# A change to a kernel

A Trainium2 kernel in Tile for eight cores. Each change is traced through the code before it is run; then its result is given, and at the end why.

## The inputs

From the reference program:

~~~python
kernel_name = 'mk_prb_d1_jaxref_r4_488456'
_drawn_inputs = setup_float32
def setup_float32(seed: int=0):
    np.random.seed(seed)
    _w = jnp.asarray
    def _L0_attn_setup():
        import jax, jax.numpy as jnp
        import numpy as np
        B, L, D = (4, 1024, 256)
        LN_EPS = 1e-05
        SCAN_EPS = 1e-08
        key = jax.random.key(0)
        ks = jax.random.split(key, 5)
        s = 1.0 / np.sqrt(D)
        return {'X': jax.random.normal(ks[0], (B, L, D), dtype=jnp.float32), 'Wa': jax.random.normal(ks[1], (D, D), dtype=jnp.float32) * s, 'ba': jnp.zeros((D,), dtype=jnp.float32), 'Wb': jax.random.normal(ks[2], (D, D), dtype=jnp.float32) * s, 'bb': jnp.zeros((D,), dtype=jnp.float32), 'Wc': jax.random.normal(ks[3], (D, D), dtype=jnp.float32) * s, 'bc': jnp.zeros((D,), dtype=jnp.float32), 'gamma': jnp.ones((D,), dtype=jnp.float32), 'beta': jnp.zeros((D,), dtype=jnp.float32), 'h0': jax.random.normal(ks[4], (1, D), dtype=jnp.float32)}
    _L0_attn_in = _L0_attn_setup()
    def _L0_ffn_setup():
        import jax, jax.numpy as jnp
        import numpy as np
        EMB = 256
        FF = 4 * EMB
        def _ternary(w):
            scale = jnp.maximum(jnp.mean(jnp.abs(w)), 1e-08)
            w_t = jnp.clip(jnp.round(w / scale), -1.0, 1.0)
            return w + jax.lax.stop_gradient(w_t - w)
        key = jax.random.key(0)
        kx, k1, k2, kb1, kb2 = jax.random.split(key, 5)
        x = jax.random.normal(kx, (4, 512, EMB), dtype=jnp.float32)
        lim1 = 1.0 / np.sqrt(EMB)
        lim2 = 1.0 / np.sqrt(FF)
        W1 = jax.random.uniform(k1, (FF, EMB), jnp.float32, -lim1, lim1)
        b1 = jax.random.uniform(kb1, (FF,), jnp.float32, -lim1, lim1)
        W2 = jax.random.uniform(k2, (EMB, FF), jnp.float32, -lim2, lim2)
        b2 = jax.random.uniform(kb2, (EMB,), jnp.float32, -lim2, lim2)
        return {'x': x, 'W1': W1, 'b1': b1, 'W2': W2, 'b2': b2}
    _L0_ffn_in = _L0_ffn_setup()
    _d = {'L0_attn_X': _L0_attn_in['X'], 'L0_attn_Wa': _L0_attn_in['Wa'], 'L0_attn_ba': _L0_attn_in['ba'], 'L0_attn_Wb': _L0_attn_in['Wb'], 'L0_attn_bb': _L0_attn_in['bb'], 'L0_attn_Wc': _L0_attn_in['Wc'], 'L0_attn_bc': _L0_attn_in['bc'], 'L0_attn_gamma': _L0_attn_in['gamma'], 'L0_attn_beta': _L0_attn_in['beta'], 'L0_attn_h0': _L0_attn_in['h0'], 'L0_ffn_W1': _L0_ffn_in['W1'], 'L0_ffn_b1': _L0_ffn_in['b1'], 'L0_ffn_W2': _L0_ffn_in['W2'], 'L0_ffn_b2': _L0_ffn_in['b2']}
    _x0 = _d['L0_attn_X']
    _d['L0_attn_X'] = jax.random.normal(jax.random.fold_in(jax.random.key(0), 1), (4, 1024, 256), dtype=_x0.dtype)
    del _x0
    return _d
def setup_float32(seed=0):
    import zlib
    import numpy as np
    out = dict(_drawn_inputs(seed))
    spreads = {'L0_attn_ba': (0.0, 0.8),
     'L0_attn_bb': (0.0, 2.0),
     'L0_attn_bc': (0.0, 2.0),
     'L0_attn_gamma': (1.0, 0.6),
     'L0_attn_beta': (0.0, 0.8)}
    factors = {'L0_attn_Wa': 8.0,
     'L0_attn_Wb': 8.0,
     'L0_attn_Wc': 8.0,
     'L0_attn_h0': 39.373,
     'L0_ffn_b1': 24.272,
     'L0_ffn_b2': 64.0}
    for name, (base, spread) in spreads.items():
        noise = np.random.default_rng([zlib.crc32(name.encode()), seed]).standard_normal(out[name].shape)
        drawn = base * np.exp(spread * noise) if base else spread * noise
        out[name] = jnp.asarray(drawn.astype(out[name].dtype))
    for name, factor in factors.items():
        out[name] = (out[name] * factor).astype(out[name].dtype)
    return out
def setup_inputs():
    return {k: jnp.asarray(v).astype(jnp.bfloat16) for k, v in setup_float32(0).items()}
~~~

## The kernel

This version passes the check below.

~~~python
import math
import concourse.tile as tile
from concourse import masks, mybir
from concourse.replica_groups import get_cc_xor_peer_info
EPS = 1e-5
SCAN_EPS = 1e-8
HALF_NEG_LN_SCAN_EPS = -0.5 * math.log(SCAN_EPS)
ALL = ("core_a", "core_b", "hbm")
def input_shard_spec():
    return {
        "L0_attn_X": (("core_a", "core_b"), "hbm", None),
        "L0_attn_Wb": (ALL, None),
        "L0_attn_Wc": (ALL, None),
        "L0_ffn_W1": (ALL, None),
        "L0_ffn_W2": (None, ALL),
    }
def kernel(tc, ins, outs):
    nc = tc.nc
    dt = mybir.dt
    bf, f32, u16, i16 = dt.bfloat16, dt.float32, dt.uint16, dt.int16
    A = mybir.AluOpType
    AF = mybir.ActivationFunctionType
    AX = mybir.AxisListType
    ET = mybir.EngineType
    x_in = ins["L0_attn_X"]
    out = outs[0]
    with (
        tc.sbuf_pool(name="sb", bufs=1) as sb,
        tc.psum_pool(name="ps", bufs=1) as ps,
    ):
        every = sb.tile([128, 2, 4, 4, 256], bf, name="every")
        parts = sb.tile([128, 8, 2], f32, name="parts")
        wbc = sb.tile([128, 2, 2, 8, 32], bf, name="wbc")
        wall = [sb.tile([128, 8, 256], bf, name=f"wall{i}") for i in range(2)]
        cin = [sb.tile([128, 1], f32, name=f"cin{e}") for e in range(2)]
        hin = [sb.tile([128, 1], f32, name=f"hin{e}") for e in range(2)]
        remote = [t[:] for t in (every, parts, wbc, *wall, *cin, *hin)]
        with (
            tc.manual_schedule(engines={ET.PE, ET.DVE, ET.Activation, ET.Pool, ET.SP}),
            tc.collective(replica_groups=[list(range(8))], shared_outs=remote, sems=23) as cc,
        ):
            s_part, s_bc = cc.sems[0], cc.sems[1]
            s_w, s_c, s_h, s_out = cc.sems[2:4], cc.sems[4:6], cc.sems[6:8], cc.sems[11:23]
            s_sent, s_mine, s_fin = cc.sems[8:11]
            n_sent = nc.gpsimd.remote_dma_broadcast_local_sem_inc
            def to(arm, xor):
                pi = get_cc_xor_peer_info(arm.logical, xor)
                return dict(pid=pi.peer_pid, routing_id=pi.peer_routing_id, dma_engine_mask=pi.peer_dma_mask)
            def engines_to(arm, xor):
                return bin(get_cc_xor_peer_info(arm.logical, xor).peer_dma_mask).count("1")
            def engines_from(arm, xor):
                return bin(get_cc_xor_peer_info(arm.logical ^ xor, xor).peer_dma_mask).count("1")
            x = sb.tile([128, 4, 256], bf, name="x")
            xr = x_in[0].rearrange("(c p j) d -> c p j d", c=2, p=128)
            nc.sync.dma_start(out=x[:, 0:2, :], in_=xr[0])
            nc.scalar.dma_start(out=x[:, 2:4, :], in_=xr[1])
            wraw = sb.tile([128, 512], bf, name="wraw")
            nc.sync.dma_start(out=wraw[:, 0:256], in_=ins["L0_ffn_W1"][:, :])
            nc.scalar.dma_start(out=wraw[:, 256:512].rearrange("p (t f) -> p t f", t=2), in_=ins["L0_ffn_W2"].rearrange("(t p) f -> p t f", p=128))
            wna = sb.tile([128, 2, 256], bf, name="wna")
            nc.sync.dma_start(out=wna[:], in_=ins["L0_attn_Wa"].rearrange("(t p) d -> p t d", p=128))
            bcraw = sb.tile([64, 256], bf, name="bcraw")
            vA = sb.tile([6, 128], bf, name="vA")
            vB = sb.tile([12, 128], bf, name="vB")
            rows = sb.tile([1, 256], bf, name="rows")
            b2 = sb.tile([128, 256], bf, name="b2")
            def vec(eng, dst, name, row, n):
                src = ins[name]
                src = src[0] if len(src.shape) == 2 else src
                eng.dma_start(out=dst[row : row + n, :], in_=src.rearrange("(r c) -> r c", c=128))
            vec(nc.sync, vA, "L0_attn_gamma", 0, 2)
            vec(nc.sync, vA, "L0_attn_beta", 2, 2)
            vec(nc.sync, vA, "L0_attn_ba", 4, 2)
            nc.sync.dma_start(out=bcraw[0:32, :], in_=ins["L0_attn_Wb"][:, :])
            nc.sync.dma_start(out=bcraw[32:64, :], in_=ins["L0_attn_Wc"][:, :])
            nc.gpsimd.dma_start(out=b2[:], in_=ins["L0_ffn_b2"].rearrange("(o d) -> o d", o=1).broadcast_to([128, 256]))
            onesb = sb.tile([128, 128], bf, name="onesb")
            nc.vector.memset(onesb[:], 1.0)
            ident = sb.tile([128, 128], bf, name="ident")
            masks.make_identity(nc, ident[:])
            mhalf = sb.tile([128, 1], f32, name="mhalf")
            nc.vector.memset(mhalf[:], -0.5)
            ones = sb.tile([128, 128], f32, name="ones")
            nc.vector.memset(ones[:], 1.0)
            zeros = sb.tile([128, 512], f32, name="zeros")
            nc.vector.memset(zeros[:], 0.0)
            junk = sb.tile([128, 1], f32, name="junk")
            nc.scalar.activation(junk[:], mhalf[:], AF.Softplus)
            half = sb.tile([128, 128], bf, name="half")
            nc.gpsimd.tensor_scalar(out=half[:], in0=ident[:], scalar1=0.5, scalar2=None, op0=A.mult)
            cc.wait_entry_barrier(synchronizes=remote)
            nc.sync.dma_start(out=rows[:], in_=ins["L0_attn_bb"].rearrange("(o d) -> o d", o=1))
            vec(nc.sync, vB, "L0_attn_h0", 0, 2)
            vec(nc.sync, vB, "L0_attn_bc", 2, 2)
            vec(nc.sync, vB, "L0_ffn_b1", 4, 8)
            def bank(i, shape, dtype, name):
                return ps.tile(shape, dtype, tag=f"b{i}", bufs=1, name=name)
            warm = bank(5, [128, 512], f32, "warm")
            def keep_warm(n):
                for _ in range(n):
                    nc.tensor.matmul(warm[:], lhsT=onesb[:], rhs=onesb[:, None, :].broadcast_to([128, 4, 128]), start=True, stop=True)
            keep_warm(7)
            st = sb.tile([128, 4, 6], f32, name="st")
            mv = sb.tile([128, 4, 2], f32, name="mv")
            vz = sb.tile([128, 4], f32, name="vz")
            vx = sb.tile([128, 4], f32, name="vx")
            rz = sb.tile([128, 4], f32, name="rz")
            rx = sb.tile([128, 4], f32, name="rx")
            z = [sb.tile([128, 256], bf, name=f"z{j}") for j in range(4)]
            xn = [sb.tile([128, 256], bf, name=f"xn{j}") for j in range(4)]
            r = [sb.tile([128, 2, 256], f32, name=f"r{c}") for c in range(2)]
            xb = [sb.tile([128, 2, 256], f32, name=f"xb{c}") for c in range(2)]
            def add_b2(c):
                for jj in range(2):
                    nc.gpsimd.tensor_tensor(out=xb[c][:, jj, :], in0=x[:, 2 * c + jj, :], in1=b2[:], op=A.add)
            def bn_stats(j):
                nc.vector.bn_stats(out=st[:, j, :], in_=x[:, j, :])
            def bn_aggr(j):
                nc.vector.bn_aggr(out=mv[:, j, :], in_=st[:, j : j + 1, :])
            def rstd_z(g):
                sl = slice(2 * g, 2 * g + 2)
                nc.vector.tensor_scalar(out=vz[:, sl], in0=mv[:, sl, 1], scalar1=1.0 + EPS, scalar2=EPS * EPS, op0=A.mult, op1=A.add)
                nc.gpsimd.tensor_tensor(out=rz[:, sl], in0=vz[:, sl], in1=mhalf[:].broadcast_to([128, 2]), op=A.pow)
            def norm(eng, dst, j, rs):
                eng.tensor_scalar(out=dst[:], in0=x[:, j, :], scalar1=mv[:, j, 0:1], scalar2=rs[:, j : j + 1], op0=A.subtract, op1=A.mult)
            part = sb.tile([128, 2], f32, name="part")
            aw = sb.tile([128, 512], bf, name="aw")
            bn_stats(0)
            bn_stats(1)
            bn_aggr(0)
            bn_aggr(1)
            bn_stats(2)
            rstd_z(0)
            bn_stats(3)
            bn_aggr(2)
            bn_aggr(3)
            rstd_z(1)
            nc.vector.tensor_scalar(out=aw[:].bitcast(u16), in0=wraw[:].bitcast(u16), scalar1=0x7FFF, scalar2=None, op0=A.bitwise_and)
            tw = bank(4, [128, 512], bf, "tw")
            for k in range(4):
                nc.tensor.transpose(tw[:, k * 128 : (k + 1) * 128], wraw[:, k * 128 : (k + 1) * 128], ident[:])
            twa = bank(2, [128, 2, 256], bf, "twa")
            for k in range(2):
                for e in range(2):
                    nc.tensor.transpose(twa[:, k, e * 128 : (e + 1) * 128], wna[:, e, k * 128 : (k + 1) * 128], ident[:])
            sums = bank(3, [128, 4], f32, "sums")
            for i in range(2):
                for k in range(2):
                    nc.tensor.matmul(sums[:, i : i + 1], lhsT=aw[:, (2 * i + k) * 128 : (2 * i + k + 1) * 128], rhs=onesb[:, 0:1], start=k == 0, stop=k == 1)
            waT = sb.tile([128, 2, 256], bf, name="waT")
            nc.scalar.copy(part[:], sums[:, 0:2])
            nc.scalar.copy(waT[:], twa[:])
            tvA = bank(0, [128, 6], bf, "tvA")
            nc.tensor.transpose(tvA[:], vA[:], ident[0:6, 0:6])
            vAT = sb.tile([128, 6], f32, name="vAT")
            keep_warm(1)
            tz = [bank(6 + k, [128, 512], bf, f"tz{k}") for k in range(2)]
            def turn_z(j):
                for k in range(2):
                    nc.tensor.transpose(tz[k][:, j * 128 : (j + 1) * 128], z[j][:, k * 128 : (k + 1) * 128], ident[:])
            nc.vector.tensor_scalar(out=vx[:], in0=mv[:, :, 1], scalar1=EPS, scalar2=None, op0=A.add)
            cc.remote_dma_broadcast_einops(parts[:], part[:], remote_sem=s_part, repeat="R p f -> S p R f", local_sem=s_sent)
            norm(nc.vector, z[0], 0, rz)
            norm(nc.vector, z[1], 1, rz)
            turn_z(0)
            turn_z(1)
            tbc = bank(1, [128, 2, 64], bf, "tbc")
            for k in range(2):
                nc.tensor.transpose(tbc[:, k, :], bcraw[:, k * 128 : (k + 1) * 128], ident[0:64, 0:64])
            mbc = sb.tile([128, 2, 2, 32], bf, name="mbc")
            nc.scalar.copy(mbc[:].rearrange("p k w f -> p k (w f)"), tbc[:])
            nc.gpsimd.tensor_tensor(out=rx[:], in0=vx[:], in1=mhalf[:].broadcast_to([128, 4]), op=A.pow)
            cc.remote_dma_broadcast_einops(wbc[:], mbc[:], remote_sem=s_bc, repeat="R p k w f -> S p k w R f", local_sem=s_sent)
            nc.vector.tensor_copy(vAT[:], tvA[:])
            gam, bet, ba = vAT[:, 0:2], vAT[:, 2:4], vAT[:, 4:6]
            bah = sb.tile([128, 2, 2], f32, name="bah")
            norm(nc.vector, z[2], 2, rz)
            norm(nc.vector, z[3], 3, rz)
            turn_z(2)
            turn_z(3)
            zT = [sb.tile([128, 512], bf, name=f"zT{k}") for k in range(2)]
            tvB = bank(5, [128, 12], bf, "tvB")
            vBT = sb.tile([128, 12], f32, name="vBT")
            h0, bc, b1 = vBT[:, 0:2], vBT[:, 2:4], vBT[:, 4:12]
            cc.wait_inc(s_part, 16, acquire=[parts[:]])
            tot = sb.tile([128, 2], f32, name="tot")
            keep_warm(2)
            def in_order(t):
                return t[:].rearrange("d (c p j) -> d c j p", c=2, j=2)
            def by_tile(t):
                return t[:].rearrange("d (c j p) -> d c j p", c=2, j=2)
            nc.vector.tensor_scalar(out=in_order(zT[0]), in0=by_tile(tz[0]), scalar1=gam[:, 0:1], scalar2=bet[:, 0:1], op0=A.mult, op1=A.add)
            nc.vector.tensor_scalar(out=bah[:, 0, :], in0=ba, scalar1=-1.0, scalar2=None, op0=A.mult)
            nc.vector.tensor_scalar(out=bah[:, 1, :], in0=ba, scalar1=0.5, scalar2=None, op0=A.mult)
            nc.vector.tensor_reduce(out=tot[:], in_=parts[:].rearrange("p r w -> p w r"), op=A.add, axis=AX.X)
            nc.scalar.activation(in_order(zT[1]), by_tile(tz[1]), AF.Identity, bias=bet[:, 1:2], scale=gam[:, 1:2])
            pa = [bank(e, [128, 512], f32, f"pa{e}") for e in range(2)]
            for e in range(2):
                for k in range(2):
                    nc.tensor.matmul(pa[e][:], lhsT=waT[:, k, e * 128 : (e + 1) * 128], rhs=zT[k][:], start=k == 0, stop=k == 1)
                if e == 0:
                    nc.tensor.matmul(sums[:, 2:4], lhsT=ones[:], rhs=tot[:], start=True, stop=True)
            nc.tensor.transpose(tvB[:], vB[:], ident[0:12, 0:12])
            sc = sb.tile([128, 2], f32, name="sc")
            norm(nc.vector, xn[2], 2, rx)
            norm(nc.vector, xn[3], 3, rx)
            nc.vector.tensor_scalar(out=sc[:], in0=sums[:, 2:4], scalar1=1.0 / 262144.0, scalar2=1e-8, op0=A.mult, op1=A.max)
            norm(nc.gpsimd, xn[0], 0, rx)
            norm(nc.gpsimd, xn[1], 1, rx)
            inv = sb.tile([128, 2], f32, name="inv")
            nc.vector.reciprocal(inv[:], sc[:])
            q = [sb.tile([128, 256], i16, name=f"q{i}") for i in range(2)]
            wt = [sb.tile([128, 256], bf, name=f"wt{i}") for i in range(2)]
            def send_w(i):
                cc.remote_dma_broadcast_einops(wall[i][:], wt[i][:], remote_sem=s_w[i], repeat="R p f -> S p R f", local_sem=s_sent)
            def scale_w(i):
                nc.vector.tensor_scalar(out=q[i][:], in0=tw[:, 256 * i : 256 * i + 256], scalar1=inv[:, i : i + 1], scalar2=1.0, op0=A.mult, op1=A.min)
            def clip_w(i):
                nc.vector.tensor_scalar(out=wt[i][:], in0=q[i][:], scalar1=-1.0, scalar2=None, op0=A.max)
            scale_w(0)
            nc.vector.tensor_copy(vBT[:], tvB[:])
            clip_w(0)
            send_w(0)
            cs, sp = [], []
            spsum = sb.tile([128, 2], f32, name="spsum")
            msg = sb.tile([128, 2], f32, name="msg")
            for e in range(2):
                t = sb.tile([128, 512], f32, name=f"sp{e}")
                nc.scalar.activation(t[:], pa[e][:], AF.Softplus, bias=bah[:, 0, e : e + 1], scale=-1.0, accum_out=spsum[:, e : e + 1])
                sp.append(t)
                nc.gpsimd.tensor_scalar(out=msg[:, e : e + 1], in0=spsum[:, e : e + 1], scalar1=-0.5, scalar2=HALF_NEG_LN_SCAN_EPS, op0=A.mult, op1=A.add)
                for arm in tc.SwitchCoreId([ET.Pool], n=128):
                    if arm.logical % 2 == 0:
                        cc.remote_dma(cin[e][:], msg[:, e : e + 1], remote_sem=s_c[e], local_sem=s_mine, **to(arm, 1))
                        cc.wait_inc(s_mine, engines_to(arm, 1), acquire_for_writing=[msg[:, e : e + 1]])
                        nc.gpsimd.memset(cin[e][:], HALF_NEG_LN_SCAN_EPS)
                        nc.gpsimd.tensor_scalar(out=hin[e][:], in0=h0[:, e : e + 1], scalar1=2.0, scalar2=None, op0=A.mult)
                    else:
                        cc.wait_inc(s_c[e], engines_from(arm, 1), acquire=[cin[e][:]])
                        cc.wait_inc(s_h[e], engines_from(arm, 1), acquire=[hin[e][:]])
            nc.scalar.activation(junk[:], mhalf[:], AF.Gelu)
            cc.wait_inc(s_bc, 16, acquire=[wbc[:]])
            onesr = onesb[0:1, None, :].broadcast_to([1, 4, 128])
            def project(w, name, banks, bias, e):
                t = bank(banks[e], [128, 512], f32, f"{name}{e}")
                for k in range(2):
                    nc.tensor.matmul(t[:], lhsT=wbc[:, k, w, 4 * e : 4 * e + 4, :].rearrange("p r f -> p (r f)"), rhs=zT[k][:], start=k == 0, stop=k == 1 and not bias)
                if bias:
                    nc.tensor.matmul(t[:], lhsT=rows[:, e * 128 : (e + 1) * 128], rhs=onesr, start=False, stop=True)
                return t
            pb = [project(0, "pb", (2, 3), True, 0)]
            tx = bank(6, [128, 2, 512], bf, "tx")
            for j in (2, 3, 0, 1):
                for k in range(2):
                    nc.tensor.transpose(tx[:, k, j * 128 : (j + 1) * 128], xn[j][:, k * 128 : (k + 1) * 128], ident[:])
            pb.append(project(0, "pb", (2, 3), True, 1))
            pc = [project(1, "pc", (4, 1), False, 0)]
            xT = sb.tile([128, 2, 512], bf, name="xT")
            for e in range(2):
                c = sb.tile([128, 512], f32, name=f"cs{e}")
                nc.vector.tensor_tensor_scan(c[:], sp[e][:], zeros[:], 0.0, A.add, A.add)
                cs.append(c)
                if e == 0:
                    scale_w(1)
                    clip_w(1)
                    nc.vector.tensor_copy(xT[:], tx[:])
            send_w(1)
            for i in range(2):
                cc.wait_inc(s_w[i], 16, acquire=[wall[i][:]])
            hT = [sb.tile([128, 8, 256], bf, name=f"hT{c}") for c in range(2)]
            acc = {}
            ph = {}
            def alloc_ph(p):
                ph[p] = bank((7, 0, 5, 7, 0, 5, 2, 3)[p], [128, 2, 256], f32, f"ph{p}")
            def ffn1(p):
                c, g = divmod(p, 4)
                if p not in ph:
                    alloc_ph(p)
                for i in range(2):
                    for k in range(2):
                        nc.tensor.matmul(ph[p][:, i, :], lhsT=wall[0][:, 2 * g + i, k * 128 : (k + 1) * 128], rhs=xT[:, k, c * 256 : (c + 1) * 256], start=k == 0, stop=k == 1)
            def gelu(p):
                c, g = divmod(p, 4)
                for i in range(2):
                    f = 2 * g + i
                    nc.scalar.activation(hT[c][:, f, :], ph[p][:, i, :], AF.Gelu, bias=b1[:, f : f + 1])
            def alloc_acc(c):
                if c == 0:
                    t = bank(6, [128, 2, 256], f32, "acc0")
                    acc[0, 0], acc[0, 1] = t[:, 0, :], t[:, 1, :]
                    acc[0] = t
                else:
                    for jj in range(2):
                        acc[1, jj] = bank((7, 0)[jj], [128, 256], f32, f"acc1{jj}")[:]
            def ffn2(p, tiles=(0, 1)):
                c, g = divmod(p, 4)
                if c == 0 and g == 0:
                    alloc_acc(0)
                for i in range(2):
                    for jj in tiles:
                        nc.tensor.matmul(acc[c, jj], lhsT=hT[c][:, 2 * g + i, jj * 128 : (jj + 1) * 128], rhs=wall[1][:, 2 * g + i, :], start=g + i == 0 and (c, jj) != (0, 1), stop=False, skip_group_check=True)
            def add_y(c, tiles=(0, 1)):
                for e in range(2):
                    for jj in tiles:
                        nc.tensor.matmul(acc[c, jj][:, e * 128 : (e + 1) * 128], lhsT=y_sb[e][:, 256 * c : 256 * c + 256].rearrange("d (p j) -> d j p", j=2)[:, jj, :], rhs=half[:], start=False, stop=e == 1, skip_group_check=True)
            a_sb, w_sb, u_sb, h_sb = {}, {}, {}, {}
            def tanh_a(e):
                t = sb.tile([128, 512], f32, name=f"ta{e}")
                nc.scalar.activation(t[:], pa[e][:], AF.Tanh, bias=bah[:, 1, e : e + 1], scale=0.5)
                a_sb[e] = sb.tile([128, 512], f32, name=f"a{e}")
                nc.gpsimd.tensor_scalar(out=a_sb[e][:], in0=t[:], scalar1=0.5, scalar2=0.5, op0=A.mult, op1=A.add)
            def tanh_w(e):
                w_sb[e] = sb.tile([128, 512], f32, name=f"tw{e}")
                nc.scalar.activation(w_sb[e][:], cs[e][:], AF.Tanh, bias=cin[e][:], scale=-0.5)
            def residual(c):
                for jj in range(2):
                    j = 2 * c + jj
                    nc.gpsimd.tensor_tensor(out=r[c][:, jj, :], in0=xb[c][:, jj, :], in1=xn[j][:], op=A.add)
            def scan_h(e):
                u_sb[e] = sb.tile([128, 512], f32, name=f"u{e}")
                nc.vector.scalar_tensor_tensor(out=u_sb[e][:], in0=w_sb[e][:], scalar=1.0, in1=pb[e][:], op0=A.add, op1=A.mult)
                h_sb[e] = sb.tile([128, 512], f32, name=f"h{e}")
                nc.vector.tensor_tensor_scan(h_sb[e][:], a_sb[e][:], u_sb[e][:], hin[e][:], A.mult, A.add)
            def send_h(e):
                for arm in tc.SwitchCoreId([ET.Pool], n=128):
                    if arm.logical % 2 == 0:
                        cc.remote_dma(hin[e][:], h_sb[e][:, 511:512], remote_sem=s_h[e], local_sem=s_mine, **to(arm, 1))
                        if e == 0:
                            cc.wait_inc(s_mine, engines_to(arm, 1), acquire_for_writing=[h_sb[e][:]])
            add_b2(0)
            tanh_a(0)
            tanh_w(0)
            residual(0)
            ffn1(0)
            ffn1(1)
            scan_h(0)
            send_h(0)
            gelu(0)
            tanh_a(1)
            tanh_w(1)
            pcs = sb.tile([128, 512], f32, name="pcs")
            nc.scalar.activation(pcs[:], pc[0][:], AF.Identity, bias=bc[:, 0:1])
            y_sb = [sb.tile([128, 512], bf, name=f"y{e}") for e in range(2)]
            scan_h(1)
            for c in range(2):
                sl = slice(256 * c, 256 * c + 256)
                nc.gpsimd.tensor_tensor(out=y_sb[0][:, sl], in0=pcs[:, sl], in1=h_sb[0][:, sl], op=A.mult)
            send_h(1)
            add_b2(1)
            ffn1(2)
            ffn2(0)
            gelu(1)
            pc.append(project(1, "pc", (4, 1), False, 1))
            for c in range(2):
                sl = slice(256 * c, 256 * c + 256)
                nc.vector.scalar_tensor_tensor(out=y_sb[1][:, sl], in0=pc[1][:, sl], scalar=bc[:, 1:2], in1=h_sb[1][:, sl], op0=A.add, op1=A.mult)
            ffn1(3)
            ffn2(1)
            gelu(2)
            ffn1(4)
            ffn2(2)
            gelu(3)
            ffn1(5)
            ffn2(3)
            residual(1)
            fo = sb.tile([128, 4, 256], bf, name="fo")
            ov = out.rearrange("b (h c p j) d -> h c p b j d", h=2, c=2, p=128)
            pieces = ((0, (0, 1)), (1, (0,)), (1, (1,)))
            def finish(arm, i):
                c, tiles = pieces[i]
                rank = arm.logical % 8
                add_y(c, tiles)
                t0, t1 = tiles[0], tiles[-1] + 1
                sl = slice(2 * c + t0, 2 * c + t1)
                dst = fo[:, sl, :] if rank else every[:, 0, 0, sl, :]
                if c:
                    nc.vector.tensor_tensor(out=dst[:, 0, :], in0=acc[1, t0], in1=r[1][:, t0, :], op=A.add)
                else:
                    nc.vector.tensor_tensor(out=dst, in0=acc[0][:], in1=r[0][:], op=A.add)
                if rank:
                    cc.remote_dma(every[:, rank % 2, rank // 2, sl, :], dst, remote_sem=s_out[4 * i + 2 * (rank % 2) + rank // 4], local_sem=s_fin, **to(arm, rank))
                    cc.wait_inc(s_fin, engines_to(arm, rank), acquire_for_writing=[dst], block_collective=i == 2)
            def store(arm, i, h, bs):
                c, tiles = pieces[i]
                t0, t1 = tiles[0], tiles[-1] + 1
                sl = slice(2 * c + t0, 2 * c + t1)
                bsl = slice(bs[0], bs[-1] + 1)
                n = sum(engines_from(arm, 2 * b + h) for b in bs if 2 * b + h)
                if n:
                    cc.wait_inc(s_out[4 * i + 2 * h + bs[-1] // 2], n, acquire=[every[:, h, b : b + 1, sl, :] for b in bs if 2 * b + h])
                src, dst = every[:, h, bsl, sl, :], ov[h, c][:, bsl, t0:t1, :]
                nc.sync.dma_start(out=dst.rearrange("p b j d -> p b (j d)"), in_=src.rearrange("p b j d -> p b (j d)"))
            near, far = (0, 1), (2, 3)
            gelu(4)
            gelu(5)
            alloc_ph(6)
            alloc_ph(7)
            alloc_acc(1)
            cc.wait_inc(s_sent, 4 * n_sent, acquire_for_writing=[part[:], mbc[:], wt[0][:], wt[1][:]], block_collective=True)
            for arm in tc.SwitchCoreId([ET.PE, ET.DVE, ET.Activation, ET.Pool, ET.SP], n=128):
                rank = arm.logical % 8
                if rank % 2 == 0:
                    finish(arm, 0)
                for p in (6, 7):
                    ffn1(p)
                    gelu(p)
                if rank % 2 == 1:
                    finish(arm, 0)
                for p in range(4, 8):
                    ffn2(p, (0,))
                finish(arm, 1)
                for p in range(4, 8):
                    ffn2(p, (1,))
                if rank % 2 == 0:
                    cc.wait_inc(s_mine, engines_to(arm, 1), acquire_for_writing=[h_sb[1][:]], block_collective=True)
                finish(arm, 2)
                if rank == 0:
                    for i, h, bs in (
                        (0, 0, (0,)), (0, 0, (1,)), (0, 0, far), (0, 1, near), (0, 1, far),
                        (1, 0, near), (1, 1, near), (1, 0, far), (1, 1, far),
                        (2, 0, near), (2, 1, near), (2, 0, far), (2, 1, far),
                    ):
                        store(arm, i, h, bs)
~~~

## The check

Each version is built for the chip and then run in the instruction-level simulator with its race detector on. The run must end, and the outputs must be finite and agree with the reference within bounds. A version can fail by a data race, a semaphore race, a deadlock, NaN or inf, wrong values, a read of memory that it has not written, or a refusal by the build. The simulator fills memory that was never written with NaN and refuses most reads of bytes that still belong to an earlier tile. Tile gives a tile its slot at its first write; tiles of one tag take their slots in the order in which the code first writes them, while other ready work may be reordered; a deadlock over slots is found when the kernel is built.

## Change 1, to the kernel above

~~~diff
--- before.py
+++ after.py
@@ -86,8 +86,6 @@
             nc.vector.memset(zeros[:], 0.0)
             junk = sb.tile([128, 1], f32, name="junk")
             nc.scalar.activation(junk[:], mhalf[:], AF.Softplus)
-            half = sb.tile([128, 128], bf, name="half")
-            nc.gpsimd.tensor_scalar(out=half[:], in0=ident[:], scalar1=0.5, scalar2=None, op0=A.mult)
             cc.wait_entry_barrier(synchronizes=remote)
             nc.sync.dma_start(out=rows[:], in_=ins["L0_attn_bb"].rearrange("(o d) -> o d", o=1))
             vec(nc.sync, vB, "L0_attn_h0", 0, 2)
@@ -125,6 +123,9 @@
                 eng.tensor_scalar(out=dst[:], in0=x[:, j, :], scalar1=mv[:, j, 0:1], scalar2=rs[:, j : j + 1], op0=A.subtract, op1=A.mult)
             part = sb.tile([128, 2], f32, name="part")
             aw = sb.tile([128, 512], bf, name="aw")
+            for i in range(2):
+                sl = slice(256 * i, 256 * i + 256)
+                nc.gpsimd.tensor_scalar(out=aw[:, sl].bitcast(u16), in0=wraw[:, sl].bitcast(u16), scalar1=0x7FFF, scalar2=None, op0=A.bitwise_and)
             bn_stats(0)
             bn_stats(1)
             bn_aggr(0)
@@ -135,7 +136,6 @@
             bn_aggr(2)
             bn_aggr(3)
             rstd_z(1)
-            nc.vector.tensor_scalar(out=aw[:].bitcast(u16), in0=wraw[:].bitcast(u16), scalar1=0x7FFF, scalar2=None, op0=A.bitwise_and)
             tw = bank(4, [128, 512], bf, "tw")
             for k in range(4):
                 nc.tensor.transpose(tw[:, k * 128 : (k + 1) * 128], wraw[:, k * 128 : (k + 1) * 128], ident[:])
@@ -184,31 +184,28 @@
             h0, bc, b1 = vBT[:, 0:2], vBT[:, 2:4], vBT[:, 4:12]
             cc.wait_inc(s_part, 16, acquire=[parts[:]])
             tot = sb.tile([128, 2], f32, name="tot")
+            sc = sb.tile([128, 2], f32, name="sc")
+            inv = sb.tile([128, 2], f32, name="inv")
+            nc.vector.tensor_reduce(out=tot[:], in_=parts[:].rearrange("p r w -> p w r"), op=A.add, axis=AX.X)
+            nc.tensor.matmul(sums[:, 2:4], lhsT=ones[:], rhs=tot[:], start=True, stop=True)
             keep_warm(2)
             def in_order(t):
                 return t[:].rearrange("d (c p j) -> d c j p", c=2, j=2)
             def by_tile(t):
                 return t[:].rearrange("d (c j p) -> d c j p", c=2, j=2)
             nc.vector.tensor_scalar(out=in_order(zT[0]), in0=by_tile(tz[0]), scalar1=gam[:, 0:1], scalar2=bet[:, 0:1], op0=A.mult, op1=A.add)
+            nc.vector.tensor_scalar(out=sc[:], in0=sums[:, 2:4], scalar1=1.0 / 262144.0, scalar2=1e-8, op0=A.mult, op1=A.max)
             nc.vector.tensor_scalar(out=bah[:, 0, :], in0=ba, scalar1=-1.0, scalar2=None, op0=A.mult)
             nc.vector.tensor_scalar(out=bah[:, 1, :], in0=ba, scalar1=0.5, scalar2=None, op0=A.mult)
-            nc.vector.tensor_reduce(out=tot[:], in_=parts[:].rearrange("p r w -> p w r"), op=A.add, axis=AX.X)
+            nc.vector.reciprocal(inv[:], sc[:])
             nc.scalar.activation(in_order(zT[1]), by_tile(tz[1]), AF.Identity, bias=bet[:, 1:2], scale=gam[:, 1:2])
             pa = [bank(e, [128, 512], f32, f"pa{e}") for e in range(2)]
             for e in range(2):
                 for k in range(2):
                     nc.tensor.matmul(pa[e][:], lhsT=waT[:, k, e * 128 : (e + 1) * 128], rhs=zT[k][:], start=k == 0, stop=k == 1)
-                if e == 0:
-                    nc.tensor.matmul(sums[:, 2:4], lhsT=ones[:], rhs=tot[:], start=True, stop=True)
             nc.tensor.transpose(tvB[:], vB[:], ident[0:12, 0:12])
-            sc = sb.tile([128, 2], f32, name="sc")
-            norm(nc.vector, xn[2], 2, rx)
-            norm(nc.vector, xn[3], 3, rx)
-            nc.vector.tensor_scalar(out=sc[:], in0=sums[:, 2:4], scalar1=1.0 / 262144.0, scalar2=1e-8, op0=A.mult, op1=A.max)
             norm(nc.gpsimd, xn[0], 0, rx)
             norm(nc.gpsimd, xn[1], 1, rx)
-            inv = sb.tile([128, 2], f32, name="inv")
-            nc.vector.reciprocal(inv[:], sc[:])
             q = [sb.tile([128, 256], i16, name=f"q{i}") for i in range(2)]
             wt = [sb.tile([128, 256], bf, name=f"wt{i}") for i in range(2)]
             def send_w(i):
@@ -218,8 +215,12 @@
             def clip_w(i):
                 nc.vector.tensor_scalar(out=wt[i][:], in0=q[i][:], scalar1=-1.0, scalar2=None, op0=A.max)
             scale_w(0)
+            norm(nc.vector, xn[2], 2, rx)
+            clip_w(0)
+            scale_w(1)
+            norm(nc.vector, xn[3], 3, rx)
+            clip_w(1)
             nc.vector.tensor_copy(vBT[:], tvB[:])
-            clip_w(0)
             send_w(0)
             cs, sp = [], []
             spsum = sb.tile([128, 2], f32, name="spsum")
@@ -261,8 +262,6 @@
                 nc.vector.tensor_tensor_scan(c[:], sp[e][:], zeros[:], 0.0, A.add, A.add)
                 cs.append(c)
                 if e == 0:
-                    scale_w(1)
-                    clip_w(1)
                     nc.vector.tensor_copy(xT[:], tx[:])
             send_w(1)
             for i in range(2):
@@ -330,32 +329,30 @@
             add_b2(0)
             tanh_a(0)
             tanh_w(0)
-            residual(0)
             ffn1(0)
             ffn1(1)
             scan_h(0)
+            residual(0)
             send_h(0)
             gelu(0)
+            gelu(1)
             tanh_a(1)
             tanh_w(1)
-            pcs = sb.tile([128, 512], f32, name="pcs")
-            nc.scalar.activation(pcs[:], pc[0][:], AF.Identity, bias=bc[:, 0:1])
             y_sb = [sb.tile([128, 512], bf, name=f"y{e}") for e in range(2)]
             scan_h(1)
-            for c in range(2):
-                sl = slice(256 * c, 256 * c + 256)
-                nc.gpsimd.tensor_tensor(out=y_sb[0][:, sl], in0=pcs[:, sl], in1=h_sb[0][:, sl], op=A.mult)
             send_h(1)
             add_b2(1)
+            half = sb.tile([128, 128], bf, name="half")
+            nc.gpsimd.tensor_scalar(out=half[:], in0=ident[:], scalar1=0.5, scalar2=None, op0=A.mult)
             ffn1(2)
             ffn2(0)
-            gelu(1)
+            ffn1(3)
+            ffn2(1)
             pc.append(project(1, "pc", (4, 1), False, 1))
             for c in range(2):
                 sl = slice(256 * c, 256 * c + 256)
-                nc.vector.scalar_tensor_tensor(out=y_sb[1][:, sl], in0=pc[1][:, sl], scalar=bc[:, 1:2], in1=h_sb[1][:, sl], op0=A.add, op1=A.mult)
-            ffn1(3)
-            ffn2(1)
+                for e in range(2):
+                    nc.vector.scalar_tensor_tensor(out=y_sb[e][:, sl], in0=pc[e][:, sl], scalar=bc[:, e : e + 1], in1=h_sb[e][:, sl], op0=A.add, op1=A.mult)
             gelu(2)
             ffn1(4)
             ffn2(2)
~~~

### Trace

1. The hunks in order.
 - `half` leaves its place before the entry barrier.
 - `aw` moves from one VectorE instruction to two GpSimd ones (columns 0:256 and 256:512), ahead of `bn_stats(0)`; the old line goes.
 - The `sums[:, 2:4]` matmul, `sc` and `inv` move ahead of the `pa` matmuls (bank b3), and `tot`, already ahead of them, moves further up.
 - `scale_w(0)`, `norm` of `xn[2]`, `clip_w(0)`, `scale_w(1)`, `norm` of `xn[3]`, `clip_w(1)` and the `vBT` copy now stand in that order. `scale_w(1)` and `clip_w(1)` leave the scan loop (b4 `tw`, `q`, `wt`).
 - `residual(0)` goes after `scan_h(0)`, and `gelu(1)` before `tanh_a(1)`.
 - `pcs` and the GpSimd product go; `y_sb[0]` is made by VectorE from `pc[0]`.
 - `half` is made after `add_b2(1)`.
 - `ffn1(3)` and `ffn2(1)` precede the second `pc`.

2. Is the new `aw` legal and complete? It reads `wraw` in SBUF, 16-bit, and writes SBUF, so no PSUM operand reaches GpSimd. The slices for i=0 and i=1 are 0:256 and 256:512, which cover all 512 columns. The matmul for (i,k) reads 128 columns from (2i+k)*128: 0, 128, 256 and 384, all written. The `wraw` halves come from two DMAs that Tile tracks. Whether the builder takes `bitwise_and` on u16 from GpSimd, the Trainium skill does not say. The engine is a programmable integer core and the operand is 16-bit, so the printed lines show no conflict, but this stays the open doubt.

3. Does `aw` on Pool close a cycle? Pool's earlier work is the identity, the `b2` DMA and the entry barrier. The `aw` pair waits only for the `wraw` loads. `rstd_z(0)` then waits for `vz`, which VectorE makes from `x`. The `part` send on Pool waits for `sums[:, 0:2]`, which needs `aw`, already earlier on Pool. No loop.

4. Early `tot`. VectorE reaches `nc.vector.tensor_reduce(out=tot[:], ...)` after `cc.wait_inc(s_part, 16, acquire=[parts[:]])`. Could a core stall there before its own `part` is sent? The send needs the `aw` matmuls and `nc.scalar.copy(part[:], sums[:, 0:2])`, and on Pool the `rstd_z` pows. All their VectorE inputs, `vz` included, stand before `tot`. `mbc` and `rx` need `tbc` and `vx`, also earlier. Every core can send without any peer's `tot`, so the count of 16 is met.

5. The `sums` bank. `sums[:, 2:4]` with `start=True` clears b3's written bits, not its data, by the Trainium skill's PSUM page. Columns 0:2 had their last accumulating matmul earlier, and ScalarE's read of them is ordered within the one tile. `sc` reads 2:4 after that matmul, then `inv` reads `sc`. `ones` is set near the top. `pb[1]` takes b3 only after `sc` has read.

6. The ternary weights. `scale_w(0)` writes `q[0]` from `tw[:, 0:256]` and `inv[:, 0:1]`; `clip_w(0)` follows it, one norm between. `scale_w(1)` reads `tw[:, 256:512]`, with `q[1]` and `wt[1]` separate tiles. Does b4 free in time? `pc0`'s first write waits for both reads of `tw`, and both now stand earlier on VectorE. The sends stay in place: `send_w(0)` after `clip_w(0)`, `send_w(1)` after the scans. Four broadcasts remain for `4 * n_sent`.

7. `vBT` is copied after `clip_w(1)`; its source `tvB` was transposed after `pa`. First readers are `h0` on Pool, later in the code, and `b1` in the gelus. Written under that name first.

8. Cross-core order around `hin`. An odd core's Pool waits on `s_h[e]` inside the softplus loop, ahead of its `send_w(1)`. Does an even core's `send_h(1)` now need something the odd core has yet to send? On the even core `scan_h(1)` needs `tanh_w(1)`, and ScalarE now runs `gelu(1)` before it. `gelu(1)` needs `ph1`, thus `wall[0]` and `xT`. `wall[0]` comes from `send_w(0)`, which every Pool issues before that loop. `xT` comes from local `xn`. `wall[1]` enters only at `ffn2`, which nothing before `send_h(1)` reads. The suspected cycle is absent.

9. `residual(0)` still precedes `send_h(0)` on Pool. It needs `xb[0]` from `add_b2(0)`, and `xn[2*0+jj]`, both done earlier. Its reader `finish` is at the end.

10. PSUM tags in write order.
 - b7: `tz1`, `ph0`, `ph3`, `acc10`. `ffn1(3)` waits for `gelu(0)`, which is early on ScalarE.
 - b0: `tvA`, `pa0`, `ph1`, `ph4`, `acc11`. `ph1` waits for `tanh_a(0)`; `ph4` waits for `gelu(1)`.
 - b5: `warm`, `tvB`, `ph2`, `ph5`. `ph5` waits for `gelu(2)`, whose input `ffn1(2)` is earlier on PE.
 - b1: `tbc`, `pa1`, `pc1`. `pc1` waits for `tanh_a(1)`, which waits for nothing later on PE.
 - b6: `tz0`, `tx`, `acc0`. `acc0` waits for the `xT` copy, made after the first scan.
 - b2 and b3: `ph6` and `ph7` wait for `scan_h(0)` and `scan_h(1)`.
 Nothing waits backwards. `ffn2(1)` before `pc1` needs `gelu(1)`, already ahead on ScalarE, and `wall[1]`, which odd cores send once `send_h(1)` arrives.

11. `y_sb[0]`: `in0=pc[0][:, sl]` in PSUM and `in1=h_sb[0][:, sl]` in SBUF, so one PSUM input, within the limit the Trainium skill gives for VectorE. For c=0 and 1, e=0 and 1, slices 0:256 and 256:512 of both `y_sb` are written. The value is (pc0 + bc0) * h0 in fp32, rounded once to bf16, as with `pcs`. Nothing still names `pcs`. `pc[0]` lives in b4, which has no later tenant. The `send_h(0)` transfer of `h_sb[0]` only reads it, so a concurrent read does no harm.

12. `half` is written from `ident` before the first `add_y`, which is called inside `finish`; the Python name exists by then. `sl` rebound in loops is local to each use.

13. Weighing. No race, cycle or stale read emerges. The riskiest new ordering is `gelu(1)` ahead of `tanh_w(1)`, closed by `send_w(0)` standing before the softplus loop. The remaining doubt is a build refusal of the 16-bit `bitwise_and` on GpSimd, which no printed line supports. The forecast is a pass.

Verdict before the run: it passes the check (chance of passing: 77 in 100).

### Result

The version was refused by the build.

~~~text
AssertionError: tensor_scalar on nc.gpsimd: op0=bitwise_and and op1=bypass must each be one of bypass, add, subtract, mult, max, min, is_equal, is_gt, is_ge, is_le, is_lt, the Pool engine's TENSOR_SCALAR op set (neuron-cc: NCC_IXCG966 "Instruction engine check failed (Pool)"; a bit-vector op pair is a Vector-engine-only form there, NCC_IBIR766). not_equal and the bit-vector ops run on nc.vector.tensor_scalar; divide, pow, mod and abs_max on neither engine's tensor_scalar
~~~

## Trying a fix

The message refuses `tensor_scalar` on `nc.gpsimd` because `op0=bitwise_and` lies outside the Pool op set; the default `op1=bypass` is in it. Change 1 put this operator in the two `nc.gpsimd.tensor_scalar` calls that write `aw`, and step 2 left their legality as an open doubt. A repair must clear the sign bit of all 512 columns of `wraw` before the first `sums` matmuls; VectorE, where the message allows the operator, can do it. The line's former place after `rstd_z(1)` fits: earlier, the statistics would queue behind the `wraw` loads. The other printed GpSimd `tensor_scalar` calls use only subtract, mult and add, and `pow` stands only in `tensor_tensor`, so no second line has this slip.

~~~diff
--- before.py
+++ after.py
@@ -124,7 +124,4 @@
             part = sb.tile([128, 2], f32, name="part")
             aw = sb.tile([128, 512], bf, name="aw")
-            for i in range(2):
-                sl = slice(256 * i, 256 * i + 256)
-                nc.gpsimd.tensor_scalar(out=aw[:, sl].bitcast(u16), in0=wraw[:, sl].bitcast(u16), scalar1=0x7FFF, scalar2=None, op0=A.bitwise_and)
             bn_stats(0)
             bn_stats(1)
@@ -137,4 +134,5 @@
             bn_aggr(3)
             rstd_z(1)
+            nc.vector.tensor_scalar(out=aw[:].bitcast(u16), in0=wraw[:].bitcast(u16), scalar1=0x7FFF, scalar2=None, op0=A.bitwise_and)
             tw = bank(4, [128, 512], bf, "tw")
             for k in range(4):
~~~

The restored instruction has the form and place that the passing kernel built with. It waits only for the `wraw` loads and precedes `vx` and `tot` on VectorE, so each core can still send `part` without a peer's total. It adds no tile, semaphore count or PSUM tenant. The refusal stopped the build before the rest of change 1 was tested; a fault in the early `tot` or the moved `gelu(1)` could still show, but their orders trace without a cycle. Chance of passing: 89 in 100.

The patched version passed the check.

The run confirms that `aw` built by VectorE clears the refusal, and that the rest of change 1 builds, ends and agrees with the reference in the simulator; the patched version was not run on a chip. The patch cures the fault for the check. It gives up the move of `aw` to GpSimd, its split into halves and its place ahead of `bn_stats(0)`. The VectorE line could also stand there. No run tested a place or another hunk alone.

## Why change 1 failed

The rule comes from the message: on GpSimd both ops of a `tensor_scalar` must be in the Pool engine's set, and the bit-vector ops run on VectorE's form. `op0` alone breaks it, already in the first trip, i=0. Before the change the engine protected this operation: the same bytes were masked by `nc.vector.tensor_scalar`. The 16-bit dtype, the SBUF placement and the split into halves played no part in the refusal.

On a chip. The build refuses this version, so no program exists and nothing reaches a chip.

The trace in hindsight. Step 2 went wrong. It reached the right line and asked the right question, then wrote "The engine is a programmable integer core and the operand is 16-bit, so the printed lines show no conflict". That assumed that a programmable core accepts every ALU op through `tensor_scalar`. Step 13 kept the doubt but dismissed it as something "which no printed line supports".

The printed code held a hint, not proof: the only bitwise op stood on `nc.vector`, while the GpSimd `tensor_scalar` calls used only `mult`, `add` and `subtract`. The op list itself came with the message.

Step 8 also misstates order: it treats an odd core's Pool as waiting on `s_h[e]` in the softplus loop. `cc.wait_inc` there only declares a count and holds no engine; that core's later reads and writes of `hin[e]` wait. Step 10's remark that odd cores send `wall[1]` "once `send_h(1)` arrives" fails alike. Step 13's reason, that `send_w(0)` stands before that loop, is true of the order but is not needed, since no `cc.wait_inc` in the loop holds Pool. Taking away a supposed wait cannot add a cycle. The conclusion that no cycle exists holds, and the patched version, which keeps these orders, ran to its end.

To carry over. When a change puts a `tensor_scalar` on `nc.gpsimd`, check each op against the Pool set in the message: bitwise ops and `not_equal` are outside it, whatever the dtype or memory.
